# A change to a kernel

A Trainium2 kernel in Tile for eight cores. Each change is traced through the code before it is run; then its result is given, and at the end why.

## The inputs

From the reference program:

~~~python
kernel_name = 'mk_conv_seq_d2_conv_nchw64_80d3bd'
~~~

The reference program's inputs, by name, type and shape, before any split over the cores:

~~~text
x: bfloat16 [16, 64, 128, 128]
L0_conv_w1: bfloat16 [64, 64, 20, 20]
L1_conv_w1: bfloat16 [64, 64, 3, 3]
L1_conv_w2: bfloat16 [64, 64, 3, 3]
L1_conv_bn0_g: bfloat16 [64]
L1_conv_bn0_b: bfloat16 [64]
L1_conv_bn0_m: bfloat16 [64]
L1_conv_bn0_v: bfloat16 [64]
L1_conv_bn1_g: bfloat16 [64]
L1_conv_bn1_b: bfloat16 [64]
L1_conv_bn1_m: bfloat16 [64]
L1_conv_bn1_v: bfloat16 [64]
L1_conv_bn2_g: bfloat16 [64]
L1_conv_bn2_b: bfloat16 [64]
L1_conv_bn2_m: bfloat16 [64]
L1_conv_bn2_v: bfloat16 [64]
L1_conv_prelu1_a: bfloat16 [64]
L1_conv_prelu2_a: bfloat16 [64]
~~~

## The kernel

This version passes the check below.

~~~python
from contextlib import ExitStack
import ml_dtypes
import numpy as np
from concourse import mybir
from concourse.bass import AP, Dst, RemoteDMATransfer
from concourse.libnrt import (
    PhysicalAddress,
    get_dma_mask_from_physical,
    logical_to_physical_core_id,
)
N = 128
K1 = 20
def _gauss_matrix(n):
    t = np.arange(-4, 5, dtype=np.float64)
    k = np.exp(-0.5 * t * t)
    k /= k.sum()
    g = np.zeros((n, n))
    for o in range(n):
        for i in range(9):
            g[o, min(max(o + i - 4, 0), n - 1)] += k[i]
    return g
def _tables():
    n = np.arange(N)
    k = np.arange(K1)
    a = 2 * np.pi * np.outer(n, k) / N
    t1 = np.concatenate([np.cos(a), np.sin(a)], 1)
    t1 = t1.reshape(64, 2, 40)
    t1 = np.concatenate([t1, t1], 0)
    r = np.zeros((N, K1, 2, 2, K1))
    b = 2 * np.pi * np.outer(n, k) / N
    neg = (-k) % K1
    for k1 in range(K1):
        psi = b + 2 * np.pi * (k1 + k)[None, :] / N
        R = [np.cos(b) - np.sin(psi), -np.sin(b) - np.cos(psi)]
        for cs in range(2):
            p, q = 0.5 * R[cs], 0.5 * R[cs][:, neg]
            if k1 <= 10:
                r[:, k1, cs] += p[:, None]
            if k1 in (0, 10) or k1 > 10:
                r[:, k1, cs, 0] += q
                r[:, k1, cs, 1] -= q
    g = _gauss_matrix(N)
    kk = np.arange(K1 + 1)
    ang = 2 * np.pi * np.outer(kk, n) / N
    c, s = np.cos(ang) @ g.T, np.sin(ang) @ g.T
    phi = (np.einsum('ab,cd->acbd', c[:K1], c[:K1]) - np.einsum('ab,cd->acbd', s[:K1], s[:K1])
           - np.einsum('ab,cd->acbd', s[1:], c[1:]) - np.einsum('ab,cd->acbd', c[1:], s[1:]))
    phi = phi.reshape(K1 * K1, N, N) / (N * N)
    return t1, r, phi, _gauss_matrix(16), _gauss_matrix(64)
G8 = [list(range(8))]
BF = mybir.dt.bfloat16
F32 = mybir.dt.float32
ET = mybir.EngineType
ACTF = mybir.ActivationFunctionType
ALU = mybir.AluOpType
ST, UN = 30, 31
def _segments(j):
    if j == 0:
        return [(0, 0, 3, 401)]
    if j == 1:
        return [(0, 0, 30, 0), (1, 20, 10, 30)]
    c = 40 + 60 * (j - 2)
    if j < 7:
        return [(0, 0, 30, c), (1, 0, 30, c + 30)]
    return [(0, 0, 31, c), (1, 0, 30, c + 31)]
def _modes():
    cols = [-1] * 404
    for j in range(1, 8):
        for s, u0, n, c in _segments(j):
            for i in range(n):
                a, b = divmod(ST * (j - 1) + u0 + i, K1)
                k, m = a * K1 + b, ((-a) % K1) * K1 + (-b) % K1
                cols[c + i] = k if not s else m if m != k else -1
    return cols
NS = 3
VECS = [
    "L1_conv_bn0_g", "L1_conv_bn0_b", "L1_conv_bn0_m", "L1_conv_bn0_v",
    "L1_conv_bn1_g", "L1_conv_bn1_b", "L1_conv_bn1_m", "L1_conv_bn1_v",
    "L1_conv_bn2_g", "L1_conv_bn2_b", "L1_conv_bn2_m", "L1_conv_bn2_v",
    "L1_conv_prelu1_a", "L1_conv_prelu2_a",
]
def input_shard_spec():
    return {"x": (("core_a", "core_b", "hbm"), None, None, None)}
def _peer(arm, r):
    lg = arm.logical - arm.logical % 8 + r
    ph = logical_to_physical_core_id(lg, arm.node_id_4)
    pa = PhysicalAddress.from_phys(ph, node_id=arm.node_id_4)
    return pa, get_dma_mask_from_physical(int(arm) % 128, ph)
def _peer_mask_to(arm, r):
    lg = arm.logical - arm.logical % 8 + r
    return get_dma_mask_from_physical(logical_to_physical_core_id(lg, arm.node_id_4), int(arm) % 128)
def _a2a_masks(arm):
    reach = [_peer(arm, r)[1] for r in range(8)]
    free = list(range(16))
    out = [0] * 8
    for r in sorted(range(8), key=lambda r: bin(reach[r]).count("1")):
        pick = [e for e in free if reach[r] >> e & 1][:2]
        out[r] = sum(1 << e for e in pick)
        free = [e for e in free if e not in pick]
    return out
def kernel(tc, ins, outs):
    nc = tc.nc
    out = outs[0]
    x, w1 = ins["x"], ins["L0_conv_w1"]
    def const(name, a):
        return nc.inline_tensor(np.ascontiguousarray(a, dtype=np.float32).astype(ml_dtypes.bfloat16), name=name)
    t1_np, r_np, phi_np, gb, gc = _tables()
    basis_np = np.zeros((404, N, 66))
    for i, m in enumerate(_modes()):
        if m >= 0:
            basis_np[i, :, 0:33] = phi_np[m][:, 0:33]
            basis_np[i, :, 34:66] = phi_np[m][:, 96:128]
    basis_np = basis_np.reshape(4, 101, N, 66).transpose(1, 2, 0, 3)
    bd_np = np.zeros((128, 128))
    bd_np[:64, :64] = gc.T
    bd_np[64:, 64:] = gc.T
    gsel_np = np.zeros((4, 8, 2, 2, 2, 4, 2, 8))
    for q in range(4):
        for s in range(2):
            for b in range(16):
                for par in range(2):
                    gsel_np[q, b // 2, s, b % 2, par, q, s] = gb[par::2, b]
    c_t1 = const("c_t1", t1_np.reshape(128, 80))
    c_rt = const("c_rt", r_np.reshape(128, 1600))
    c_basis = const("c_basis", basis_np)
    c_misc = const("c_misc", np.concatenate([np.eye(128), bd_np, gsel_np.reshape(128, 128)], 1))
    es = ExitStack()
    with es:
        es.enter_context(tc.manual_schedule())
        keep = es.enter_context(tc.sbuf_pool(name="keep", bufs=1))
        psum = es.enter_context(tc.psum_pool(name="psum", bufs=1))
        def pa_(tag="pa", bufs=None):
            return psum.tile([128, 512], F32, name="p_" + tag, tag=tag, bufs=bufs or {"pa": 3, "pb": 4, "pd": 1}[tag])
        basis = keep.tile([101, N, 4, 66], BF, name="basis")
        stg = [keep.tile([128, 4 if i < 2 else 8, 128], BF, name=f"stg{i}") for i in range(7)]
        misc = keep.tile([128, 384], BF, name="misc")
        ident, bdg = misc[:, 0:128], misc[:, 128:256]
        gsel = misc[:, 256:384].rearrange("p (a n) -> p a n", a=2)
        t1 = keep.tile([128, 2, 40], BF, name="t1")
        V = keep.tile([14, 64], BF, name="V")
        V2 = keep.tile([14, 128], BF, name="V2")
        P = keep.tile([128, 14], F32, name="P")
        wl = [keep.tile([128, 3, 2, 2, 64], BF, name=f"wl{i}") for i in range(2)]
        sc = keep.tile([128, 20], F32, name="sc")
        xc = keep.tile([128, 66], BF, name="xc")
        hc = keep.tile([128, 65], BF, name="hc")
        c2 = keep.tile([128, 64], BF, name="c2")
        zt = keep.tile([101, 4, 128], BF, name="zt")
        tmps = [keep.tile([128, 4, 2, 35], F32, name=f"tmp{i}") for i in range(2)]
        xr = [keep.tile([128, 64, 74], BF, name=f"xr{i}") for i in range(2)]
        xb = [keep.tile([128, 66, 2, 38], BF, name=f"xb{i}") for i in range(2)]
        big = keep.tile([128, NS * 7168], BF, name="big")
        slots = [big[:, 7168 * i : 7168 * (i + 1)].rearrange("p (r e) -> p r e", r=7) for i in range(NS)]
        xt = big[:, 0:16384].rearrange("p (c a w) -> p c a w", c=64, a=2)
        S1 = big[:, 16384 : 16384 + 5120].rearrange("p (k n) -> p k n", k=40)
        hbt = keep.tile([128, 2 * 4810], BF, name="hbt")
        hb = [hbt[:, 4810 * i : 4810 * (i + 1)].rearrange("p (u w) -> p u w", w=74) for i in range(2)]
        at = [0]
        def cut(n):
            at[0] += n
            return hbt[:, at[0] - n : at[0]]
        rt = cut(1600).rearrange("p (a b c) -> p a b c", a=20, b=2)
        Wt = cut(64 * 51).rearrange("p (o m) -> p o m", o=64)
        Xc = cut(440)
        Xs = cut(7 * 4 * UN).rearrange("p (j s b m) -> p j s b m", j=7, s=2, b=2)
        X1 = cut(8 * 4 * UN).rearrange("p (j s b m) -> p j s b m", j=8, s=2, b=2)
        Yb = cut(512).rearrange("p (g o) -> p g o", g=8)
        Zs = cut(512).rearrange("p (r s m) -> p r s m", r=8, s=2)
        Z2 = cut(404)
        wc = [stg[2 + i][0:64].rearrange("p a b -> p (a b)")[:, 0:576] for i in range(2)]
        wr = [stg[4 + i][0:64].rearrange("p a b -> p (a b)")[:, 0:576] for i in range(2)]
        c1 = ExitStack()
        cc = c1.enter_context(tc.collective(replica_groups=G8, shared_outs=[X1], sems=1))
        nc.scalar.dma_start(out=t1[:].rearrange("p a b -> p (a b)"), in_=c_t1[:])
        nc.scalar.dma_start(out=misc[:], in_=c_misc[:])
        for i, wname in enumerate(["L1_conv_w1", "L1_conv_w2"]):
            nc.scalar.dma_start(out=wc[i], in_=ins[wname].rearrange("o i a b -> o (i a b)"))
        for i, v in enumerate(VECS):
            nc.gpsimd.dma_start(out=V[i : i + 1, :], in_=ins[v].rearrange("(a c) -> a c", a=1))
        xv = x.rearrange("b c (h p) w -> b h c (p w)", p=2)
        chunks = [(b, 16 * k, 16) for k in range(3) for b in range(2)] + [(0, 48, 16), (1, 48, 8), (1, 56, 8)]
        for n, (b, c0, cn) in enumerate(chunks):
            nc.sync.dma_start(out=xt[64 * b : 64 * b + 64, c0 : c0 + cn].rearrange("p c a w -> p c (a w)"), in_=xv[b, :, c0 : c0 + cn, :])
            if n == 5:
                nc.sync.dma_start(out=rt.rearrange("p a b c -> p (a b c)"), in_=c_rt[:])
        w1f = w1.rearrange("i o a b -> i o (a b)")
        gate = []
        def load_basis(rows, after=None):
            for r0, r1 in rows:
                d = nc.sync.dma_start(out=basis[:, r0:r1], in_=c_basis[:, r0:r1])
                if after is not None:
                    tc.add_manual_dep(d.ins, after.ins.name, mybir.DependencyInfo(mybir.DependencyClass.Sync, mybir.DependencyReason.DATA), reason="paced load")
        nc.gpsimd.memset(Wt, 0.0)
        for arm in tc.SwitchCoreId([ET.SP], 128):
            me = arm.logical % 8
            if me == 0:
                load_basis([(0, 6), (6, 12), (12, 18), (18, 24), (24, 30)])
                continue
            k0 = ST * (me - 1)
            ex = [k - k0 for k in range(20, 220, 20) if 0 <= k - k0 < UN]
            lo = min([20] + [30 - u for u in ex])
            nc.sync.dma_start(out=Wt[0:64, :, 0:UN], in_=w1f[:, :, k0 : k0 + UN])
            if k0 == 0:
                nc.sync.dma_start(out=Wt[64:128, :, 30:50], in_=w1f[:, :, 0:20])
                nc.sync.dma_start(out=Wt[64:128, :, 10:30], in_=w1f[:, :, 380:400])
            else:
                nc.sync.dma_start(out=Wt[64:128, :, lo:51], in_=w1f[:, :, 370 - k0 + lo : 421 - k0])
            load_basis([(0, 6)])
        eps = sc[:, 9:10]
        nc.vector.memset(eps, 1e-5)
        nc.scalar.activation(sc[:, 18:19], eps, ACTF.Sqrt)
        nc.vector.memset(xc[:], 0.0)
        for i in range(2):
            nc.gpsimd.memset(wl[i][:], 0.0)
            nc.gpsimd.tensor_copy(wr[i].rearrange("p (b a i) -> p b a i", b=3, a=3), wc[i].rearrange("p (i a b) -> p b a i", a=3, b=3))
        for b in range(2):
            xb2 = xb[b][:].rearrange("p v k w -> p v (k w)")
            nc.gpsimd.memset(xr[b][:, :, 33:39], 0.0)
            nc.gpsimd.memset(xr[b][:, :, 72:74], 0.0)
            nc.gpsimd.memset(xb2[:, 0:66:65], 0.0)
            nc.gpsimd.memset(xb2[:, 1:65, 0:76:75], 0.0)
            nc.gpsimd.memset(xb2[:, 1:65, 34:42], 0.0)
        def stage1(n, engines):
            b, c0, cn = chunks[n]
            for h in range(0, cn, 8):
                ps = pa_("pa")
                for j in range(8):
                    for p in range(2):
                        nc.tensor.matmul(ps[:, 40 * j : 40 * j + 40], lhsT=xt[64 * b : 64 * b + 64, c0 + h + j, p, :], rhs=t1[64 * b : 64 * b + 64, p, :], start=p == 0, stop=p == 1)
                bc = 64 * b + c0 + h
                dst = S1[:, :, bc : bc + 8].rearrange("p k n -> p n k")
                src = ps[:, 0:320].rearrange("p (n k) -> p n k", n=8)
                (nc.scalar.copy if engines[h // 8] == "a" else nc.vector.tensor_copy)(dst, src)
        for n in range(6):
            stage1(n, "va")
        pv = pa_("pb")
        nc.vector.tensor_copy(V2[:, 0:64], V[:])
        nc.vector.tensor_copy(V2[:, 64:128], V[:])
        nc.tensor.matmul(pv[:, 0:14], lhsT=V2[:], rhs=ident[0:14, 0:14], start=True, stop=True)
        nc.vector.tensor_copy(P[:], pv[:, 0:14])
        P3 = P[:, 0:12].rearrange("p (k f) -> p k f", k=3)
        s3, t3, q3 = sc[:, 0:3], sc[:, 3:6], sc[:, 6:9]
        nc.scalar.activation(q3, P3[:, :, 3], ACTF.Sqrt, bias=eps)
        nc.vector.reciprocal(q3, q3)
        nc.vector.tensor_mul(s3, q3, P3[:, :, 0])
        nc.vector.tensor_mul(q3, s3, P3[:, :, 2])
        nc.vector.tensor_sub(t3, P3[:, :, 1], q3)
        s0, s1, s2 = (sc[:, i : i + 1] for i in range(3))
        t0, tb1, tb2 = (sc[:, i : i + 1] for i in range(3, 6))
        a1, a2 = P[:, 12:13], P[:, 13:14]
        g1, b2 = sc[:, 10:11], sc[:, 11:12]
        nc.vector.tensor_scalar(g1, a1, 1.0, None, ALU.is_le)
        nc.vector.tensor_scalar(g1, g1, 2.0, -1.0, ALU.mult, ALU.add)
        nc.vector.tensor_scalar(b2, a2, -1.0, 1.0, ALU.mult, ALU.add)
        s1g, t1g, xo = (sc[:, i : i + 1] for i in range(12, 15))
        nc.vector.tensor_mul(s1g, s1, g1)
        nc.vector.tensor_mul(t1g, tb1, g1)
        nc.vector.tensor_mul(xo, s0, tb2)
        nc.vector.tensor_sub(xo, t0, xo)
        nc.vector.tensor_scalar(xc[:, 1:65], xc[:, 1:65], t0, None, ALU.add)
        nc.vector.tensor_scalar(wr[1], wr[1], s2[0:64], None, ALU.mult)
        stage1(6, "aa")
        stage1(7, "v")
        stage1(8, "a")
        pX = pa_("pb")
        for n, k1 in enumerate(range(20)):
            for cs in range(2):
                r = min(k1, 20 - k1)
                dst = pX[:, 0:440].rearrange("p (e k) -> p e k", e=2)[:, :, 20 * r : 20 * r + 20]
                nc.tensor.matmul(dst, lhsT=S1[:, 20 * cs + k1, :], rhs=rt[:, k1, cs, :], start=n + cs == 0, stop=n + cs == 20, skip_group_check=True)
        nc.vector.tensor_copy(Xc, pX[:, 0:440])
        for n, (h, s, b) in enumerate((h, s, b) for h in range(2) for s in range(2) for b in range(2)):
            dst = Xs[64 * h : 64 * h + 64, :, s, b, :]
            v = Xc[64 * b : 64 * b + 64, 220 * (h ^ s) : 220 * (h ^ s) + 211]
            src = AP(v.tensor, v.offset, [v.ap[0], [ST, 7], [1, UN]])
            sg = -1.0 if (h, s) == (0, 1) else 1.0
            if n % 2:
                nc.scalar.mul(dst, src, sg)
            else:
                xs_done = nc.vector.tensor_scalar(dst, src, sg, None, ALU.mult)
        for arm in tc.SwitchCoreId([ET.Pool], 128):
            me, ms = arm.logical % 8, _a2a_masks(arm)
            tr = []
            for r in range(8):
                pa, _ = _peer(arm, r)
                src = Xs[:, (r - 1) % 7].rearrange("p s b m -> p (s b m)")
                tr.append(RemoteDMATransfer(dma_engine_mask=ms[r], src=src, dst=Dst(X1[:, me].rearrange("p s b m -> p (s b m)"), rid=pa.rid, pnc=pa.pnc, write_sem=cc.sems[0].sem)))
            cc.remote_dma_fused(tr)
        cc.wait_inc(cc.sems[0], 16, acquire=[X1])
        c1.close()
        for arm in tc.SwitchCoreId([ET.SP], 128):
            if arm.logical % 8 == 0:
                load_basis([(30, 36), (36, 42), (42, 48)], xs_done)
            else:
                load_basis([(6, 12), (12, 18), (18, 24)], xs_done)
        def warm(n):
            pd = pa_("pd")
            for _ in range(n):
                nc.tensor.matmul(pd[:, 0:384], lhsT=ident, rhs=misc[:], start=True, stop=True)
        for i in range(2):
            pA, pB = pa_("pb"), pa_("pb")
            idn = ident[0:64, 0:64]
            for kx in range(3):
                wk = wr[i].rearrange("p (b n) -> p b n", b=3)[:, kx]
                c = slice(64 * kx, 64 * kx + 64)
                d = slice(192 + 64 * kx, 256 + 64 * kx)
                nc.tensor.matmul(pA[:, c], lhsT=wk[:, 0:128], rhs=idn, start=True, stop=True)
                nc.tensor.matmul(pA[:, d], lhsT=wk[:, 64:192], rhs=idn, start=True, stop=True)
                nc.tensor.matmul(pB[0:64, c], lhsT=wk[:, 128:192], rhs=idn, start=True, stop=True)
                nc.tensor.matmul(pB[64:128, c], lhsT=wk[:, 0:64], rhs=idn, start=True, stop=True)
            f, lo, hi = slice(0, 128), slice(0, 64), slice(64, 128)
            for dst, src, h in (
                (wl[i][:, :, 0, 0, :], pA[:, 0:192], f),
                (wl[i][:, :, 1, 1, :], pA[:, 192:384], f),
                (wl[i][lo, :, 1, 0, :], pB[lo, 0:192], lo),
                (wl[i][hi, :, 0, 1, :], pB[hi, 0:192], hi),
            ):
                src = src.rearrange("p (k o) -> p k o", k=3)
                if h is f:
                    nc.scalar.activation(dst, src, ACTF.Identity, scale=g1[h] if i else 1.0)
                elif i:
                    nc.vector.tensor_scalar(dst, src, g1[h], None, ALU.mult)
                else:
                    nc.vector.tensor_copy(dst, src)
        for b in range(2):
            xb2 = xb[b][:].rearrange("p v k w -> p v (k w)")
            nc.vector.tensor_scalar(xb2[:, 1:65, 34:42], xb2[:, 1:65, 34:42], t0, None, ALU.add)
        def conv(ps, i, src):
            for kx in range(3):
                for sl in range(2):
                    nc.tensor.matmul(ps, lhsT=wl[i][:, kx, sl].rearrange("p a o -> p (a o)"), rhs=src(kx, sl), start=kx + sl == 0, stop=kx + sl == 3)
        for arm in tc.SwitchCoreId([ET.DVE], 128):
            me = arm.logical % 8
            for u in range(UN):
                if me and (ST * (me - 1) + u) % 20 == 0:
                    nc.vector.tensor_copy(Wt[64:128, :, 50 - u : 51 - u], Wt[64:128, :, 30 - u : 31 - u])
        warm(14)
        pY = [pa_("pa"), pa_("pa")]
        X1v = X1.rearrange("p r s b m -> p (r s b) m")
        for u in range(UN):
            g, q = u // 4, u % 4
            for h in range(2):
                nc.tensor.matmul(pY[h][32 * q : 32 * q + 32, 64 * g : 64 * g + 64], lhsT=X1v[64 * h : 64 * h + 64, :, u], rhs=Wt[64 * h : 64 * h + 64, :, 50 - u if h else u], start=True, stop=True)
        Yf = Yb.rearrange("p g o -> p (g o)")
        Ya = xt.rearrange("p c a w -> p (c a w)")[:, 0:512]
        for p, lo, hi in ((128, 0, 448), (96, 448, 512)):
            nc.scalar.copy(Ya[0:p, lo:hi], pY[1][0:p, lo:hi])
            nc.vector.tensor_add(Yf[0:p, lo:hi], Ya[0:p, lo:hi], pY[0][0:p, lo:hi])
        for h in range(2):
            pZ = pa_("pb")
            for g in range(4 * h, 4 * h + 4):
                k, n = (128, 64) if g < 7 else (96, 48)
                for par in range(2):
                    nc.tensor.matmul(pZ[64 * par : 64 * par + 64, 64 * (g % 4) : 64 * (g % 4) + n], lhsT=Yb[0:k, g, :], rhs=gsel[0:k, par, 0:n], start=True, stop=True)
            m = 16 - h
            dst = Zs[:, :, :, 16 * h : 16 * h + m].rearrange("p r s m -> p m s r")
            src = pZ[:, 0 : 16 * m].rearrange("p (m s r) -> p m s r", s=2, r=8)
            for s in range(2):
                if h:
                    zs_done = nc.vector.tensor_copy(dst[:, :, s], src[:, :, s])
                else:
                    nc.scalar.copy(dst[:, :, s], src[:, :, s])
        with tc.collective(replica_groups=G8, shared_outs=[Z2], sems=1) as cc:
            for arm in tc.SwitchCoreId([ET.Pool], 128):
                me, ms = arm.logical % 8, _a2a_masks(arm)
                tr = []
                for r in range(8):
                    pa, _ = _peer(arm, r)
                    segs = _segments(me)
                    bits = [1 << e for e in range(16) if ms[r] >> e & 1]
                    for i, (s, u0, n, c) in enumerate(segs):
                        mask = ms[r] if len(segs) == 1 else bits[i % 2]
                        tr.append(RemoteDMATransfer(dma_engine_mask=mask, src=Zs[:, r, s, u0 : u0 + n], dst=Dst(Z2[:, c : c + n], rid=pa.rid, pnc=pa.pnc, write_sem=cc.sems[0].sem)))
                cc.remote_dma_fused(tr)
            cc.wait_inc(cc.sems[0], 16, acquire=[Z2])
        for arm in tc.SwitchCoreId([ET.SP], 128):
            if arm.logical % 8 == 0:
                load_basis([(r, r + 8) for r in range(48, 128, 8)], zs_done)
            else:
                load_basis([(r, r + 8) for r in range(24, 128, 8)], zs_done)
        pc = pa_("pb")
        conv(pc[:, 0:65], 0, lambda kx, sl: xc[:, sl : sl + 65])
        nc.scalar.activation(hc[:], pc[:, 0:65], ACTF.Identity, bias=t1g, scale=s1g)
        nc.vector.scalar_tensor_tensor(hc[:], hc[:], a1, hc[:], ALU.mult, ALU.max)
        nc.vector.memset(hc[0:64, 0:1], 0.0)
        nc.vector.memset(hc[64:128, 64:65], 0.0)
        warm(5)
        pc = pa_("pb")
        conv(pc[:, 0:64], 1, lambda kx, sl: hc[:, sl : sl + 64])
        zc = tmps[0][:].rearrange("p t k w -> p (t k w)")
        nc.scalar.activation(zc[:, 0:64], pc[:, 0:64], ACTF.Identity, bias=tb2)
        nc.scalar.activation(zc[:, 64:128], zc[:, 0:64], ACTF.Relu, scale=-1.0)
        nc.vector.scalar_tensor_tensor(c2[:], zc[:, 64:128], b2, zc[:, 0:64], ALU.mult, ALU.add)
        warm(6)
        for b in range(2):
            nc.vector.tensor_scalar(xr[b][:, :, 33:39], xr[b][:, :, 33:39], tb2, None, ALU.add)
        def prefill(i):
            n = 2 if i < 2 else 4
            ts = 0 if i == 0 else 60 if i == 6 else 8
            for b in range(2):
                for par in range(2):
                    dst = stg[i][64 * b : 64 * b + 64].rearrange("p (t a) w -> p t a w", a=2)[:, :, par, 35:93]
                    src = c2[64 * par : 64 * par + 64, ts : ts + n].unsqueeze(2).to_broadcast([64, n, 58])
                    nc.gpsimd.tensor_copy(dst, src)
        for h in range(2):
            pT = pa_("pb")
            for m in range(2):
                c = 101 * (2 * h + m)
                nc.tensor.matmul(pT[0:101, 128 * m : 128 * m + 128], lhsT=Z2[:, c : c + 101], rhs=bdg, start=True, stop=True)
            dst = zt[:, 2 * h : 2 * h + 2].rearrange("p m n -> p (m n)")
            (nc.scalar.copy if h else nc.vector.tensor_copy)(dst, pT[0:101, 0:256])
        def inverse(r0, n, first):
            tt, nt = r0 // 2, n // 2
            ps = [pa_("pa"), pa_("pa")]
            for m in range(4):
                for b in range(2):
                    for par in range(2):
                        nc.tensor.matmul(ps[b][64 * par : 64 * par + 64, 0 : nt * 66], lhsT=zt[:, m, 64 * b : 64 * b + 64], rhs=basis[:, r0 + par : r0 + n : 2, m, :], start=m == 0, stop=m == 3)
            def emit(b, bn):
                src = ps[b][:, 0 : nt * 66].rearrange("p (t k w) -> p t k w", k=2, w=33)
                if bn:
                    v = xb[b][:, 1 + tt, 0, :]
                    dst = AP(v.tensor, v.offset + 1, [v.ap[0], [76, nt], [41, 2], [1, 33]])
                    m, a = s0, t0
                else:
                    v = xr[b][:, tt, :]
                    dst = AP(v.tensor, v.offset, [v.ap[0], [74, nt], [39, 2], [1, 33]])
                    m, a = 1.0, tb2
                if b:
                    nc.scalar.activation(dst, src, ACTF.Identity, bias=a, scale=m)
                else:
                    nc.vector.tensor_scalar(dst, src, m, a, ALU.mult, ALU.add)
            if first:
                for bn in (True, False):
                    for b in range(2):
                        emit(b, bn)
                return
            for b in range(2):
                emit(b, False)
        def bn0(r0, n):
            tt, nt = r0 // 2, n // 2
            for b in range(2):
                src = xr[b][:, tt : tt + nt, 0:72].rearrange("p t (k w) -> p t k w", k=2)
                nc.vector.tensor_scalar(xb[b][:, 1 + tt : 1 + tt + nt, :, 1:37], src, s0, xo, ALU.mult, ALU.add)
        def conv1(r0, rows):
            t, nt = r0 // 2, rows // 2
            u0, n = (0, nt + 1) if r0 == 0 else (t + 1, nt)
            for b in range(2):
                p1 = pa_("pb")
                conv(p1[:, 0 : n * 72], 0, lambda kx, sl: xb[b][:, u0 + sl : u0 + sl + n, :, kx : kx + 36])
                hv = hb[b][:, u0 : u0 + n, 1:73]
                nc.scalar.activation(hv, p1[:, 0 : n * 72].rearrange("p (t w) -> p t w", w=72), ACTF.Identity, bias=t1g, scale=s1g)
                nc.vector.scalar_tensor_tensor(hv, hv, a1, hv, ALU.mult, ALU.max)
                if r0 == 0:
                    nc.vector.memset(hb[b][0:64, 0:1, :], 0.0)
                if r0 + rows == N:
                    nc.vector.memset(hb[b][64:128, 64:65, :], 0.0)
        def conv2(r0, rows, st):
            t, nt = r0 // 2, rows // 2
            for par in range(2):
                p2 = pa_("pb")
                for i in range(7):
                    kx, sl = i // 2, i % 2
                    for b in range(2):
                        if i < 6:
                            lhsT = wl[1][:, kx, sl, par, :]
                            rhs = hb[b][:, t + sl : t + sl + nt, :].rearrange("p t (k w) -> p t k w", k=2)[:, :, :, kx : kx + 35]
                        else:
                            lhsT = ident[:, 64 * par : 64 * par + 64]
                            rhs = xr[b][:, t : t + nt, :].rearrange("p t (k w) -> p t k w", k=2)[:, :, :, 0:35]
                        nc.tensor.matmul(p2[64 * b : 64 * b + 64, 0 : nt * 70], lhsT=lhsT, rhs=rhs, start=i == 0, stop=i == 6)
                tmp = tmps[par][:, 0:nt]
                z = p2[:, 0 : nt * 70].rearrange("p (t k w) -> p t k w", t=nt, k=2)
                nc.scalar.activation(tmp, z, ACTF.Relu, scale=-1.0)
                for k in range(2):
                    d = st[:, par, 93 * k : 93 * k + 35]
                    dst = AP(d.tensor, d.offset, [d.ap[0], [256, nt], [1, 35]])
                    nc.vector.scalar_tensor_tensor(dst, tmp[:, :, k], b2, z[:, :, k], ALU.mult, ALU.add)
        steps = [(0, 4), (4, 4)] + [(8 * s, 8) for s in range(1, 16)]
        def need(s):
            done = 0 if s == 0 else steps[s][0] + 2
            return done, min(N, steps[s][0] + steps[s][1] + 2) - done
        ov = out.rearrange("(k b) c h w -> b c k (h w)", b=2)
        with tc.collective(replica_groups=G8, shared_outs=slots, sems=2 * NS) as cc:
            for b in range(2):
                nc.gpsimd.memset(hb[b][:, :, 0:74:73], 0.0)
            for i in range(3):
                prefill(i)
            inverse(*need(0), True)
            for s, (r0, rows) in enumerate(steps):
                st = stg[s if s < 2 else 6 if s == 16 else 2 + (s - 2) % 4]
                conv1(r0, rows)
                if s < 16:
                    inverse(*need(s + 1), False)
                conv2(r0, rows, st[:])
                if s < 16:
                    bn0(*need(s + 1))
                g = slots[s % NS]
                data, credit = cc.sems[s % NS], cc.sems[NS + s % NS]
                stf = st[:].rearrange("p a b -> p (a b)")
                c = slice(128 * r0, 128 * (r0 + rows))
                e = 128 * rows
                for arm in tc.SwitchCoreId([ET.Pool, ET.SP], 128):
                    me = arm.logical % 8
                    if me:
                        pa, mask = _peer(arm, 0)
                        if s >= NS:
                            cc.wait_inc(credit, 2, acquire=[g], block_collective=True)
                        cc.remote_dma(g[:, me - 1, 0:e], stf, remote_sem=data, pid=pa.pnc, routing_id=pa.rid, dma_engine_mask=mask)
                    else:
                        if s >= NS:
                            cc.remote_sem_update_broadcast(credit, release=[g])
                            cc.wait_inc(credit, 2, block_collective=True)
                        if s == 0:
                            cc.wait_entry_barrier(synchronizes=[g])
                        for b in range(2):
                            nc.sync.dma_start(out=ov[b, :, 0, c], in_=stf[64 * b : 64 * b + 64])
                        total = sum(bin(_peer_mask_to(arm, r)).count("1") for r in range(1, 8))
                        cc.wait_inc(data, total, acquire=[g])
                        for b in range(2):
                            nc.sync.dma_start(out=ov[b, :, 1:8, c], in_=g[64 * b : 64 * b + 64, :, 0:e])
                if s < 4:
                    prefill(s + 3)
~~~

## The check

Each version is built for the chip and then run in the instruction-level simulator with its race detector on. The run must end, and the outputs must be finite and agree with the reference within bounds. A version can fail by a data race, a semaphore race, a deadlock, NaN or inf, wrong values, a read of memory that it has not written, or a refusal by the build. The simulator fills memory that was never written with NaN and refuses most reads of bytes that still belong to an earlier tile. Tile gives a tile its slot at its first write; tiles of one tag take their slots in the order in which the code first writes them, while other ready work may be reordered; a deadlock over slots is found when the kernel is built.

## Change 1, to the kernel above

~~~diff
--- before.py
+++ after.py
@@ -194,7 +194,7 @@
         for arm in tc.SwitchCoreId([ET.SP], 128):
             me = arm.logical % 8
             if me == 0:
-                load_basis([(0, 6), (6, 12), (12, 18), (18, 24), (24, 30)])
+                load_basis([(6 * i, 6 * i + 6) for i in range(6)])
                 continue
             k0 = ST * (me - 1)
             ex = [k - k0 for k in range(20, 220, 20) if 0 <= k - k0 < UN]
@@ -205,7 +205,7 @@
                 nc.sync.dma_start(out=Wt[64:128, :, 10:30], in_=w1f[:, :, 380:400])
             else:
                 nc.sync.dma_start(out=Wt[64:128, :, lo:51], in_=w1f[:, :, 370 - k0 + lo : 421 - k0])
-            load_basis([(0, 6)])
+            load_basis([(0, 6), (6, 12)])
         eps = sc[:, 9:10]
         nc.vector.memset(eps, 1e-5)
         nc.scalar.activation(sc[:, 18:19], eps, ACTF.Sqrt)
@@ -233,6 +233,35 @@
                 (nc.scalar.copy if engines[h // 8] == "a" else nc.vector.tensor_copy)(dst, src)
         for n in range(6):
             stage1(n, "va")
+        stage1(6, "va")
+        stage1(7, "v")
+        stage1(8, "a")
+        pX = pa_("pb")
+        for n, k1 in enumerate(range(20)):
+            for cs in range(2):
+                r = min(k1, 20 - k1)
+                dst = pX[:, 0:440].rearrange("p (e k) -> p e k", e=2)[:, :, 20 * r : 20 * r + 20]
+                nc.tensor.matmul(dst, lhsT=S1[:, 20 * cs + k1, :], rhs=rt[:, k1, cs, :], start=n + cs == 0, stop=n + cs == 20, skip_group_check=True)
+        nc.vector.tensor_copy(Xc, pX[:, 0:440])
+        for n, (h, s, b) in enumerate((h, s, b) for h in range(2) for s in range(2) for b in range(2)):
+            dst = Xs[64 * h : 64 * h + 64, :, s, b, :]
+            v = Xc[64 * b : 64 * b + 64, 220 * (h ^ s) : 220 * (h ^ s) + 211]
+            src = AP(v.tensor, v.offset, [v.ap[0], [ST, 7], [1, UN]])
+            sg = -1.0 if (h, s) == (0, 1) else 1.0
+            if n % 3 == 1:
+                nc.scalar.mul(dst, src, sg)
+            else:
+                (nc.gpsimd if n in (2, 5) else nc.vector).tensor_scalar(dst, src, sg, None, ALU.mult)
+        for arm in tc.SwitchCoreId([ET.Pool], 128):
+            me, ms = arm.logical % 8, _a2a_masks(arm)
+            tr = []
+            for r in range(8):
+                pa, _ = _peer(arm, r)
+                src = Xs[:, (r - 1) % 7].rearrange("p s b m -> p (s b m)")
+                tr.append(RemoteDMATransfer(dma_engine_mask=ms[r], src=src, dst=Dst(X1[:, me].rearrange("p s b m -> p (s b m)"), rid=pa.rid, pnc=pa.pnc, write_sem=cc.sems[0].sem)))
+            cc.remote_dma_fused(tr)
+        cc.wait_inc(cc.sems[0], 16, acquire=[X1])
+        c1.close()
         pv = pa_("pb")
         nc.vector.tensor_copy(V2[:, 0:64], V[:])
         nc.vector.tensor_copy(V2[:, 64:128], V[:])
@@ -241,7 +270,7 @@
         P3 = P[:, 0:12].rearrange("p (k f) -> p k f", k=3)
         s3, t3, q3 = sc[:, 0:3], sc[:, 3:6], sc[:, 6:9]
         nc.scalar.activation(q3, P3[:, :, 3], ACTF.Sqrt, bias=eps)
-        nc.vector.reciprocal(q3, q3)
+        p_done = nc.vector.reciprocal(q3, q3)
         nc.vector.tensor_mul(s3, q3, P3[:, :, 0])
         nc.vector.tensor_mul(q3, s3, P3[:, :, 2])
         nc.vector.tensor_sub(t3, P3[:, :, 1], q3)
@@ -259,44 +288,14 @@
         nc.vector.tensor_sub(xo, t0, xo)
         nc.vector.tensor_scalar(xc[:, 1:65], xc[:, 1:65], t0, None, ALU.add)
         nc.vector.tensor_scalar(wr[1], wr[1], s2[0:64], None, ALU.mult)
-        stage1(6, "aa")
-        stage1(7, "v")
-        stage1(8, "a")
-        pX = pa_("pb")
-        for n, k1 in enumerate(range(20)):
-            for cs in range(2):
-                r = min(k1, 20 - k1)
-                dst = pX[:, 0:440].rearrange("p (e k) -> p e k", e=2)[:, :, 20 * r : 20 * r + 20]
-                nc.tensor.matmul(dst, lhsT=S1[:, 20 * cs + k1, :], rhs=rt[:, k1, cs, :], start=n + cs == 0, stop=n + cs == 20, skip_group_check=True)
-        nc.vector.tensor_copy(Xc, pX[:, 0:440])
-        for n, (h, s, b) in enumerate((h, s, b) for h in range(2) for s in range(2) for b in range(2)):
-            dst = Xs[64 * h : 64 * h + 64, :, s, b, :]
-            v = Xc[64 * b : 64 * b + 64, 220 * (h ^ s) : 220 * (h ^ s) + 211]
-            src = AP(v.tensor, v.offset, [v.ap[0], [ST, 7], [1, UN]])
-            sg = -1.0 if (h, s) == (0, 1) else 1.0
-            if n % 2:
-                nc.scalar.mul(dst, src, sg)
-            else:
-                xs_done = nc.vector.tensor_scalar(dst, src, sg, None, ALU.mult)
-        for arm in tc.SwitchCoreId([ET.Pool], 128):
-            me, ms = arm.logical % 8, _a2a_masks(arm)
-            tr = []
-            for r in range(8):
-                pa, _ = _peer(arm, r)
-                src = Xs[:, (r - 1) % 7].rearrange("p s b m -> p (s b m)")
-                tr.append(RemoteDMATransfer(dma_engine_mask=ms[r], src=src, dst=Dst(X1[:, me].rearrange("p s b m -> p (s b m)"), rid=pa.rid, pnc=pa.pnc, write_sem=cc.sems[0].sem)))
-            cc.remote_dma_fused(tr)
-        cc.wait_inc(cc.sems[0], 16, acquire=[X1])
-        c1.close()
         for arm in tc.SwitchCoreId([ET.SP], 128):
-            if arm.logical % 8 == 0:
-                load_basis([(30, 36), (36, 42), (42, 48)], xs_done)
-            else:
-                load_basis([(6, 12), (12, 18), (18, 24)], xs_done)
+            a = 36 if arm.logical % 8 == 0 else 12
+            load_basis([(a + 6 * i, a + 6 * i + 6) for i in range(5)], p_done)
         def warm(n):
             pd = pa_("pd")
             for _ in range(n):
                 nc.tensor.matmul(pd[:, 0:384], lhsT=ident, rhs=misc[:], start=True, stop=True)
+        warm(2)
         for i in range(2):
             pA, pB = pa_("pb"), pa_("pb")
             idn = ident[0:64, 0:64]
@@ -337,15 +336,17 @@
         warm(14)
         pY = [pa_("pa"), pa_("pa")]
         X1v = X1.rearrange("p r s b m -> p (r s b) m")
-        for u in range(UN):
-            g, q = u // 4, u % 4
-            for h in range(2):
-                nc.tensor.matmul(pY[h][32 * q : 32 * q + 32, 64 * g : 64 * g + 64], lhsT=X1v[64 * h : 64 * h + 64, :, u], rhs=Wt[64 * h : 64 * h + 64, :, 50 - u if h else u], start=True, stop=True)
+        for h in (1, 0):
+            for u in range(UN):
+                g, q, n = u // 4 % 4, u % 4, u // 16
+                rhs = Wt[64 * h : 64 * h + 64, :, 50 - u if h else u]
+                nc.tensor.matmul(pY[n][32 * q : 32 * q + 32, 64 * g : 64 * g + 64], lhsT=X1v[64 * h : 64 * h + 64, :, u], rhs=rhs, start=h == 1 and g == 0, stop=h == 0, skip_group_check=True)
+            if h:
+                warm(1)
         Yf = Yb.rearrange("p g o -> p (g o)")
-        Ya = xt.rearrange("p c a w -> p (c a w)")[:, 0:512]
-        for p, lo, hi in ((128, 0, 448), (96, 448, 512)):
-            nc.scalar.copy(Ya[0:p, lo:hi], pY[1][0:p, lo:hi])
-            nc.vector.tensor_add(Yf[0:p, lo:hi], Ya[0:p, lo:hi], pY[0][0:p, lo:hi])
+        nc.vector.tensor_copy(Yf[:, 0:256], pY[0][:, 0:256])
+        nc.scalar.copy(Yf[:, 256:448], pY[1][:, 0:192])
+        nc.scalar.copy(Yf[0:96, 448:512], pY[1][0:96, 192:256])
         for h in range(2):
             pZ = pa_("pb")
             for g in range(4 * h, 4 * h + 4):
@@ -357,7 +358,7 @@
             src = pZ[:, 0 : 16 * m].rearrange("p (m s r) -> p m s r", s=2, r=8)
             for s in range(2):
                 if h:
-                    zs_done = nc.vector.tensor_copy(dst[:, :, s], src[:, :, s])
+                    nc.vector.tensor_copy(dst[:, :, s], src[:, :, s])
                 else:
                     nc.scalar.copy(dst[:, :, s], src[:, :, s])
         with tc.collective(replica_groups=G8, shared_outs=[Z2], sems=1) as cc:
@@ -373,14 +374,12 @@
                         tr.append(RemoteDMATransfer(dma_engine_mask=mask, src=Zs[:, r, s, u0 : u0 + n], dst=Dst(Z2[:, c : c + n], rid=pa.rid, pnc=pa.pnc, write_sem=cc.sems[0].sem)))
                 cc.remote_dma_fused(tr)
             cc.wait_inc(cc.sems[0], 16, acquire=[Z2])
-        for arm in tc.SwitchCoreId([ET.SP], 128):
-            if arm.logical % 8 == 0:
-                load_basis([(r, r + 8) for r in range(48, 128, 8)], zs_done)
-            else:
-                load_basis([(r, r + 8) for r in range(24, 128, 8)], zs_done)
         pc = pa_("pb")
         conv(pc[:, 0:65], 0, lambda kx, sl: xc[:, sl : sl + 65])
-        nc.scalar.activation(hc[:], pc[:, 0:65], ACTF.Identity, bias=t1g, scale=s1g)
+        h_done = nc.scalar.activation(hc[:], pc[:, 0:65], ACTF.Identity, bias=t1g, scale=s1g)
+        for arm in tc.SwitchCoreId([ET.SP], 128):
+            a = 66 if arm.logical % 8 == 0 else 42
+            load_basis([(a + 6 * i, a + 6 * i + 6) for i in range(6)], h_done)
         nc.vector.scalar_tensor_tensor(hc[:], hc[:], a1, hc[:], ALU.mult, ALU.max)
         nc.vector.memset(hc[0:64, 0:1], 0.0)
         nc.vector.memset(hc[64:128, 64:65], 0.0)
@@ -450,11 +449,12 @@
                 conv(p1[:, 0 : n * 72], 0, lambda kx, sl: xb[b][:, u0 + sl : u0 + sl + n, :, kx : kx + 36])
                 hv = hb[b][:, u0 : u0 + n, 1:73]
                 nc.scalar.activation(hv, p1[:, 0 : n * 72].rearrange("p (t w) -> p t w", w=72), ACTF.Identity, bias=t1g, scale=s1g)
-                nc.vector.scalar_tensor_tensor(hv, hv, a1, hv, ALU.mult, ALU.max)
+                done = nc.vector.scalar_tensor_tensor(hv, hv, a1, hv, ALU.mult, ALU.max)
                 if r0 == 0:
                     nc.vector.memset(hb[b][0:64, 0:1, :], 0.0)
                 if r0 + rows == N:
                     nc.vector.memset(hb[b][64:128, 64:65, :], 0.0)
+            return done
         def conv2(r0, rows, st):
             t, nt = r0 // 2, rows // 2
             for par in range(2):
@@ -489,12 +489,15 @@
             inverse(*need(0), True)
             for s, (r0, rows) in enumerate(steps):
                 st = stg[s if s < 2 else 6 if s == 16 else 2 + (s - 2) % 4]
-                conv1(r0, rows)
-                if s < 16:
-                    inverse(*need(s + 1), False)
-                conv2(r0, rows, st[:])
-                if s < 16:
-                    bn0(*need(s + 1))
+                h_done = conv1(r0, rows)
+                for i in (1, 2) if s == 0 else (s + 2,):
+                    if i == 2 and s == 0:
+                        conv2(r0, rows, st[:])
+                    if i < 17:
+                        inverse(*need(i), False)
+                        bn0(*need(i))
+                if s:
+                    conv2(r0, rows, st[:])
                 g = slots[s % NS]
                 data, credit = cc.sems[s % NS], cc.sems[NS + s % NS]
                 stf = st[:].rearrange("p a b -> p (a b)")
@@ -504,6 +507,8 @@
                     me = arm.logical % 8
                     if me:
                         pa, mask = _peer(arm, 0)
+                        if 1 <= s <= 5:
+                            load_basis([(68 + 10 * s + d, 68 + 10 * s + d + 5) for d in (0, 5)], h_done)
                         if s >= NS:
                             cc.wait_inc(credit, 2, acquire=[g], block_collective=True)
                         cc.remote_dma(g[:, me - 1, 0:e], stf, remote_sem=data, pid=pa.pnc, routing_id=pa.rid, dma_engine_mask=mask)
@@ -515,6 +520,8 @@
                             cc.wait_entry_barrier(synchronizes=[g])
                         for b in range(2):
                             nc.sync.dma_start(out=ov[b, :, 0, c], in_=stf[64 * b : 64 * b + 64])
+                        if s < 2:
+                            load_basis([(102, 108), (108, 114), (114, 120)] if s == 0 else [(120, 128)])
                         total = sum(bin(_peer_mask_to(arm, r)).count("1") for r in range(1, 8))
                         cc.wait_inc(data, total, acquire=[g])
                         for b in range(2):
~~~

### Trace

1. Hunks in diff order.
- Early `basis` loads: core 0 takes rows 0–36, the others 0–12.
- `stage1(6..8)`, `pX`, `Xc`, `Xs`, the first exchange and `c1.close()` move ahead of `pv`. Two `Xs` pieces go to GpSimd, and `xs_done` disappears.
- `p_done` names the reciprocal. The second basis load hangs on it, five chunks of 6.
- `warm(2)` is added (tag `pd`).
- `pY`: h is now the outer loop, tile n = u//16, both h accumulate in PSUM, and `warm(1)` sits between them. `Ya` is gone and `Yf` is copied directly.
- `zs_done` and its loads go. A third load hangs on `h_done`, six chunks of 6.
- `conv1` returns `done`.
- The main loop runs `inverse` and `bn0` one step further ahead.
- The last basis rows load inside the steps.

2. Are all 128 basis rows loaded, and before use?
- Core 0: 0–36, then a=36 gives 36–66, then a=66 gives 66–102, then s=0 gives 102–120 and s=1 gives 120–128.
- Others: 0–12, 12–42, 42–78, then `68 + 10 * s + d`: s=1 gives 78–83 and 83–88; s=5 gives 118–123 and 123–128. There is no gap on either side.
- Readers: at s=0, `need(1)` is rows 6–10 and `need(2)` is 10–18. At s≥1, `need(s+2)` starts at 8s+10 and ends at 8s+18.
- On the other cores, s=5 reads up to row 58 while code before it has loaded up to 118. s=6 reads up to 66 with all 128 loaded.
- On core 0, s=1 reads up to 26 of 120 rows.
- s=14 reads 122–128, `n` = 6. Every row is written earlier in the code than its reader, so a tracked dependency exists.

3. Can the new load gates hang?
- `p_done` waits for V, `eps` and ident, plus the vector work ahead of it, which needs the `xt` and `rt` loads. Those SP loads are issued earlier than the gated ones.
- The first `h_done` is the ACT write of `hc`, which needs `xc`, `wl`, `s1g` and `t1g`, none of them from a later SP DMA.
- In the loop, `h_done` is the DVE op at the end of `conv1(s)`. On cores 1–7 SP has only these loads in that arm, and they precede the credit wait. Core 0 passes no gate there and issues before `wait_inc(data, total)`.
- No cycle forms. Neither removed name is still used: `xs_done` and `zs_done` have no reader left.

4. Moved front block. Does anything in it need parameters computed later?
- `stage1` reads `xt` and `t1`; `pX` reads `S1` and `rt`; `Xs` reads `Xc`. None reads `P`, `sc` or `wr`.
- `stage1(6, "va")` has cn=16, so indices 0 and 1 exist. Chunks 7 and 8 have cn=8 and one letter each.
- Tag `pb` now sees `pX` before `pv`; each is read soon after its writes, with four buffers. The order of tiles follows the code.

5. GpSimd on `Xs`: legal?
- n=2 is (h,s,b)=(0,1,0): destination partitions 0–63, source 0–63, sign −1. n=5 is (1,0,1): 64–127 to 64–127, sign +1.
- Both operands are bf16 SBUF, so the ban on GpSimd in PSUM does not apply. Neither piece crosses to another core's partitions.
- n=1,4,7 go to ACT and n=0,3,6 to DVE. All eight pieces are written.
- The exchange on Pool reads all of `Xs`, including the two Pool writes. Tile generates the semaphores for accesses it sees, and `src=Xs[...]` is an operand of the transfer.

6. `pY` accumulation. First pass h=1:
- u=0..3: g=0, q=0..3, n=0, start True, output quadrant q, columns 0–64. The Trainium skill's PSUM page says such a start clears the bank's bits only over the quadrants written, so each quadrant of tile 0 is cleared exactly once, first.
- u=4: g=1, q=0, start False, bits clear, overwrite. u=15: g=3, q=3.
- u=16..19: n=1, g=0, the same clearing on the second tile. u=30: g=3, q=2.
- Second pass h=0: no start anywhere, bits set, each output adds. Each (n,q,g) gets exactly two products, one per half. The output is 32 partitions (8·2·2) and fills its quadrant, so no stale partner partitions arise.

7. Row tiles. h=1 uses operands at partitions 64–127 and h=0 at 0–63, and both now write the same banks. Could writes from two row tiles meet in a bank? The PSUM page warns that such writes are for software to keep apart.
- The nearest pair on bank n=1 is h=1 u=30 and h=0 u=16. Between them come `warm(1)`, 384 columns, and sixteen h=0 matmuls into the other bank. On bank n=0: h=1 u=15, then fifteen matmuls into n=1 and `warm(1)`, then h=0 u=0.
- `warm(1)` uses `lhsT=ident` with all 128 rows, so it occupies both row tiles. The TensorE page has matmuls starting and completing in program order, so the h=0 stream cannot run alongside the h=1 stream through this one.
- Whether the race detector credits this is not printed; by the machine's rules the pairs are apart.

8. Reading `pY`.
- `pY[0][:, 0:256]` is g 0–3, all quadrants written. `pY[1][:, 0:192]` is g 4–6. `pY[1][0:96, 192:256]` is u=28,29,30, quadrants 0–2. The unwritten quadrant 3 of that column group (u=31) is not read.
- `Yf` columns 0–256, 256–448 and 448–512 match the old g·64 layout, and `pZ` reads 96 rows at g=7.
- DVE reads one bank and ACT the other, so no collision.
- Dropping `Ya` only removes an access to `big`.

9. `pd` has one buffer; `warm(2)`, `warm(14)` and `warm(1)` each take a tile that only TensorE touches. No slot is held past its last matmul. `misc` and `ident` are loaded at the start.

10. Main loop order.
- s=0: `conv1(0)`, inverse and bn0 for step 1, `conv2(0)`, inverse and bn0 for step 2. s=1: `conv1(1)`, inverse and bn0 for step 3, `conv2(1)`. So `conv1(s)` reads `xb` rows written two steps before.
- Check s=2: r0=8, t=4, u0=5, n=4, so `xb` indices 5–9. Index 9 is pair 8, rows 16–17, inside `need(2)` = 10–18. Correct.
- s=16 reads the top index 65, the zeroed border. s=15 and s=16 skip the inverse through `i < 17`.
- `xr` (64 pairs) and `xb` (66) hold the whole image, so running ahead overwrites nothing.
- `conv2(s)` reads `hb` t..t+nt and `xr` t..t+nt−1, all written.
- PSUM: an inverse takes two of three `pa` tiles, both emitted before the next; nt=4 is 264 columns, within a bank.

11. Staging and credits: `prefill(s + 3)`, the slot index s % 3, the credit waits and `total` are untouched, and `conv2` still precedes the send of `st`.

12. Weighing. Coverage, waits, indices and written bits all close. The riskiest new access is the h=0 accumulation into banks that the other row tile wrote; it is closed by `warm(1)` under `if h:` together with program-order matmuls. The residual doubt is how strictly that row-tile rule is checked. The forecast is that the version passes.

Verdict before the run: it passes the check (chance of passing: 82 in 100).

### Result

The version failed with a data race.

~~~text
concourse.bass_interp.WorkerRaceCondition: Worker process crashed during simulation: 1 (exit code 1), 2 (exit code 1), 5 (exit code 1), 6 (exit code 1), 8 (exit code 1)
Worker 1 raised bass_rust.PsumBankConflict: PSUM bank conflict (core 0): PE WRITE(p_pa_2149) and the earlier PE WRITE(p_pa_2149) both use PSUM bank 2, partitions 0-31, and nothing orders them: the earlier instruction is PE instruction #700 and engine PE is only synchronized with PE instructions through #674. PSUM collision: two Tensor Engine matmuls from different row tiles (stationary operands at SBUF partitions 64 and 0, tiling mode 64x32) write the same PSUM bank quadrant (partitions 0-31 and 0-31) without ordering. The PE array runs different row tiles of one tiling mode concurrently; on t [cut]
Prior Instruction I-2163 :  PE Matmult out=[dt.float32@p_pa_2149_set+192:[[512, 32], [1, 64]]] in=[dt.bfloat16@hbt_129_set+617318:[[9620, 64], [51, 64]], dt.bfloat16@hbt_129_set+621864:[[9620, 64], [31, 32]]] start_tensor_calc=False stop_tensor_calc=False tile_size=(64, 32) tile_position=(64, 0) ldweights=False  layer=timed_kernel
Current Instruction I-2184 :  PE Matmult wait:S[DMAHW6_88]>=32 out=[dt.float32@p_pa_2149_set:[[512, 32], [1, 64]]] in=[dt.bfloat16@hbt_129_set+1600:[[9620, 64], [51, 64]], dt.bfloat16@hbt_129_set+6172:[[9620, 64], [31, 32]]] start_tensor_calc=False stop_tensor_calc=True tile_size=(64, 32) tile_position=(0, 0) ldweights=False  layer=timed_kernel
Prior Instruction Traceback:
File "kernel.py", line 343, in kernel
nc.tensor.matmul(pY[n][32 * q : 32 * q + 32, 64 * g : 64 * g + 64], lhsT=X1v[64 * h : 64 * h + 64, :, u], rhs=rhs, start=h == 1 and g == 0, stop=h == 0, skip_group_check=True)
~~~

## Trying a fix

The message names two TensorE writes to `p_pa_2149`, bank 2, partitions 0-31. The prior one has output +192, tile_position (64, 0) and right-hand offset 617318 = 64*9620 + 1600 + 38, so h=1, u=12. The current one has output +0 and tile_position (0, 0), so h=0, u=0. TensorE is synchronized only through #674, the prior is #700. The line `pY[n][32 * q : 32 * q + 32, ...]` with n = u // 16 set it off: both halves share each bank, `pY[1]` included. Step 7 relied on `warm(1)` and queue order, which give no completion wait for the h=1 writes. The halves need a semaphore wait or an explicit drain between them, or separate banks. Banks per half, `pY[h]`, need no stall between the passes and no read of a partial sum, so the sum moves back to evacuation.

~~~diff
--- before.py
+++ after.py
@@ -337,15 +337,17 @@
         pY = [pa_("pa"), pa_("pa")]
         X1v = X1.rearrange("p r s b m -> p (r s b) m")
+        Yf = Yb.rearrange("p g o -> p (g o)")
+        Ya = xt.rearrange("p c a w -> p (c a w)")[:, 0:512]
         for h in (1, 0):
             for u in range(UN):
-                g, q, n = u // 4 % 4, u % 4, u // 16
+                g, q = u // 4, u % 4
                 rhs = Wt[64 * h : 64 * h + 64, :, 50 - u if h else u]
-                nc.tensor.matmul(pY[n][32 * q : 32 * q + 32, 64 * g : 64 * g + 64], lhsT=X1v[64 * h : 64 * h + 64, :, u], rhs=rhs, start=h == 1 and g == 0, stop=h == 0, skip_group_check=True)
+                nc.tensor.matmul(pY[h][32 * q : 32 * q + 32, 64 * g : 64 * g + 64], lhsT=X1v[64 * h : 64 * h + 64, :, u], rhs=rhs, start=True, stop=True)
             if h:
+                nc.scalar.copy(Ya[:, 0:448], pY[1][:, 0:448])
+                nc.scalar.copy(Ya[0:96, 448:512], pY[1][0:96, 448:512])
                 warm(1)
-        Yf = Yb.rearrange("p g o -> p (g o)")
-        nc.vector.tensor_copy(Yf[:, 0:256], pY[0][:, 0:256])
-        nc.scalar.copy(Yf[:, 256:448], pY[1][:, 0:192])
-        nc.scalar.copy(Yf[0:96, 448:512], pY[1][0:96, 192:256])
+        nc.vector.tensor_add(Yf[:, 0:448], Ya[:, 0:448], pY[0][:, 0:448])
+        nc.vector.tensor_add(Yf[0:96, 448:512], Ya[0:96, 448:512], pY[0][0:96, 448:512])
         for h in range(2):
             pZ = pa_("pb")
~~~

Each row tile now writes only its own bank, so the reported pair cannot meet. Eight groups of 64 columns fill 512 exactly, and the unwritten quadrant of u=31 stays unread. `Ya` returns in `big` after the last `xt` read and rounds as in the passing kernel. Both tiles fit the three `pa` buffers. The remaining risk is a fault in the moved exchange, the paced loads or the deeper main loop that this stop hid. Chance of passing: 80 in 100.

The patched version passed the check.

The run confirms that separate banks per half remove the conflict and that the exchange, loads and main loop pass with it; the patched version was not run on a chip. The patch cures the fault. It keeps the h-outer order and `warm(1)`, but gives up the change's accumulation in PSUM and evacuation without `Ya`: the h=1 half again goes through a bf16 copy and an add.

## Why change 1 failed

The rule that decides the case is on the Trainium skill's PSUM page: different row tiles may not write one bank at the same time, and keeping them apart is left to software. Within one tile, Tile adds nothing beyond queue order between two TensorE accesses to one bank. `warm(1)` is only another matmul, into its own `pd` tile, so it adds no wait for the h=1 writes. Before the change `pY[h]` protected these lines: each row tile had its own PSUM tile.

On a chip the harm is unclear. The PSUM page measured error 1004 for such colliding writes at 4 or more columns, and here there are 64. But 18 matmuls and `warm(1)` separate this pair, so an actual overlap looks unlikely; not run.

The trace in hindsight. Step 7 went wrong. It asked the right question and then closed it with "so the h=0 stream cannot run alongside the h=1 stream through this one". It took program-order start and completion of matmuls, with a full-array matmul in between, as synchronization. The TensorE page's order does not say that one matmul has finished before the next begins; its tiling section has matmuls of different row tiles running concurrently. The printed lines `lhsT=X1v[64 * h : 64 * h + 64, :, u]` and `pY[n]` showed two row tiles on one bank, with nothing but matmuls between them.

Step 7 paired the writes by bank, where u=15 and u=30 are rightly the last h=1 writes. By bank and quadrant, as the message reports, u=12 is the last before h=0 u=0, since u=15 has q=3, and u=28 the last before h=0 u=16. Step 12 repeated the false closure. Step 10's "two steps before" does not hold for s=1, whose newest `xb` rows are written at s=0; nothing here turns on it. The trace named no second fault.

To carry over. When a change makes matmuls from different row tiles of one tiling mode write one PSUM bank and quadrant, whether they accumulate or not, look for a real wait or a drain between them, or give each row tile its own bank; queue order, or a full-array matmul in between, was not accepted as ordering here.
